# A change to a kernel

A Trainium2 kernel in raw Bass. Each change is traced through the code before it is run; then its result is given, and at the end why.

## The inputs

The reference program's inputs, by name, type and shape:

~~~text
x: float32 [4, 512, 512]
ctx_2048: float32 [4, 1024, 512]
mask_BxS2_bf1: bool [4, 1024]
L0_attn_wq_comp: float32 [512, 128]
L0_attn_wq_up: float32 [128, 2048]
L0_attn_wk: float32 [512, 128]
L0_attn_wv: float32 [512, 128]
L0_attn_q_norm_w: float32 [128]
L0_attn_k_norm_w: float32 [128]
L0_attn_sink_logit: float32 [16]
L0_attn_out_w1: float32 [4, 512, 512]
L0_attn_out_w2: float32 [2048, 512]
L0_xattn_Wq: float32 [512, 512]
L0_xattn_Wk: float32 [512, 128]
L0_xattn_Wv: float32 [512, 128]
L0_xattn_Wo: float32 [512, 512]
L0_ffn_w_gate: float32 [2048, 512]
L0_ffn_w_up: float32 [2048, 512]
L0_ffn_w_down: float32 [512, 2048]
~~~

## The kernel

This version passes the check below. Parts that the changes do not touch are left out, as marked.

~~~python
import concourse.bass as bass
from concourse import mybir
from contextlib import ExitStack
F32 = mybir.dt.float32
F32R = mybir.dt.float32r
BF16 = mybir.dt.bfloat16
U8 = mybir.dt.uint8
U32 = mybir.dt.uint32
ALU = mybir.AluOpType
ACT = mybir.ActivationFunctionType
AXX = mybir.AxisListType.X
P = 128
B, T, D = 4, 512, 512
DC = D // P
TILES = B * T // P
TPB = T // P
H1 = 16
G1 = 4
GROUPS = H1 // G1
STEPS = TILES * GROUPS
SPB = TPB * GROUPS
ROT = 64
# ... lines 23 to 26 left out
FFN_CHUNKS = 24
MAGIC = 1.5 * 2.0 ** 23
EPS_Q = 1e-5
BIG = 1e30
# ... lines 31 to 39 left out
        def sem(name):
            return stack.enter_context(nc.semaphore("x_" + name))
# ... lines 42 to 61 left out
def decoder_layer(nc, ins, out):
# ... lines 63 to 66 left out
    with ExitStack() as stack:
        shared = stack.enter_context(nc.sbuf_tensor("shared", [P, 9216], F32))
# ... lines 69 to 90 left out
def phase_self_attention(nc, x_rows, x1_rows, wq_comp, wq_up, wk, wv, q_norm_w, k_norm_w, sink,
                         w1t, w2, c_rope, c_window, c_ident, shared, w_mean, ident, ident_bf, rows, x1_stored, ffn_w, ffn_quant, ffn_total, fetch):
    with ExitStack() as stack:
        def sb(name, shape, dt=F32):
            return stack.enter_context(nc.sbuf_tensor("a_" + name, shape, dt))
# ... lines 96 to 98 left out
        def sem(name):
            sems.append(stack.enter_context(nc.semaphore("a_" + name)))
            return sems[-1]
# ... lines 102 to 104 left out
        window = sb("window", [P, 4 * P])
# ... lines 106 to 117 left out
        f_abs = shared[:, 0:4096].rearrange("p (s n) -> p s n", s=4)
        f_raw = shared[:, 4096:6144].rearrange("p (s n) -> p s n", s=2)
        f_quant = shared[:, 6144:8192].bitcast(BF16).rearrange("p (s n) -> p s n", s=4)
        f_part = sb("f_part", [P, FFN_CHUNKS])
# ... lines 122 to 125 left out
        f_clip = sb("f_clip", [P, 1])
        w12_hi = sb("w12_hi", [P, H1, D], F32R)
        w12_lo = sb("w12_lo", [P, H1, D], F32R)
# ... lines 129 to 137 stand in the diff
        mv = sb("mv", [P, 2])
        ln_var = sb("ln_var", [P, 1])
        ln_rstd = sb("ln_rstd", [P, 1])
# ... lines 141 to 147 left out
        k_ss = sb("k_ss", [P, 2])
        k_r = sb("k_r", [P, 1])
        qcT_hi = sb("qcT_hi", [P, 2, P], F32R)
# ... lines 151 to 159 stand in the diff
        qT_hi = sb("qT_hi", [P, 2, G1, P], F32R)
        qT_lo = sb("qT_lo", [P, 2, G1, P], F32R)
        s_max = sb("s_max", [P, 2, G1])
        neg_max = sb("neg_max", [P, 2, G1])
        sink_arg = sb("sink_arg", [P, 2, G1])
        sink_exp = sb("sink_exp", [P, 2, G1])
# ... lines 166 to 173 stand in the diff
        ps_pT = ps("ps_pT")
        ps_qT = ps("ps_qT")
        ps_a = ps("ps_a")
        ps_out = ps("ps_out")
        ps_front = ps("ps_front")
# ... lines 179 to 189 left out
        proj_made, v_ready, qck_ready = (
            sem(n) for n in ("proj_made", "v_ready", "qck_ready"))
# ... lines 192 to 196 left out
            sem(n) for n in ("up_made", "q_ready", "q_sq_ready", "q_ss_ready", "q_eps_ready", "q_r_ready", "neg_r_ready"))
        q_mul_ready, q_rope_ready = sem("q_mul_ready"), sem("q_rope_ready")
        qT_made, qT_hi_ready, qT_lo_ready = sem("qT_made"), sem("qT_hi_ready"), sem("qT_lo_ready")
# ... lines 200 to 206 stand in the diff
        f_raw_in = [sem(f"f_raw_in{j}") for j in range(2)]
        f_stored = [sem(f"f_stored{j}") for j in range(4)]
        f_sum_out, f_all_in = sem("f_sum_out"), sem("f_all_in")
        f_part_ready, f_sum_ready, f_total_ready, f_mean_ready, f_scale_ready = (
            sem(n) for n in ("f_part_ready", "f_sum_ready", "f_total_ready", "f_mean_ready", "f_scale_ready"))
        f_round_ready, f_clip_ready, f_quant_ready = (sem(n) for n in ("f_round_ready", "f_clip_ready", "f_quant_ready"))
        CS = range(-9, STEPS + 3)
        def blocks(t):
            n4 = t % TPB
# ... lines 216 to 221 stand in the diff
            return range(4) if c == -8 else range(2 * (c + 9), 2 * (c + 9) + 2) if -8 < c < -1 else []
        def merge_bank(m):
            return (ps_s[:, 0:2, :].rearrange("p a n -> p (a n)"), ps_s[:, 2:4, :].rearrange("p a n -> p (a n)"), ps_pT[:, :], ps_qT[:, :])[m % 4]
# ... lines 225 to 236 left out
        def raw_part(m):
            at = rows[:, m - 5, :] if m >= 5 else work[:, m * 512:(m + 1) * 512]
# ... lines 239 to 242 left out
        def _(sp):
# ... lines 244 to 266 left out
            def load_abs(k):
                if k == 0:
                    sp.wait_ge(w12_made, H1)
                if k >= 4:
                    sp.wait_ge(f_part_ready, k - 3)
                sp.dma_start(chunk_view(f_abs[:, k % 4, :], k), ffn_source(k)).then_inc(f_abs_in[k % 4], 16)
# ... lines 273 to 287 left out
            for c in range(STEPS + 3):
# ... lines 289 to 298 left out
                if c == 52:
                    for j in range(4):
                        sp.wait_ge(f_stored[j], 16 * (FFN_CHUNKS // 4))
                    sp.wait_ge(f_part_ready, FFN_CHUNKS)
# ... lines 303 to 313 left out
        def _(act):
            act.dma_start(ident[:, :], c_ident).then_inc(const_in, 16)
            act.dma_start(rope[:, :, :, :], c_rope.rearrange("(j p) a c -> p j a c", p=P)).then_inc(const_in, 16)
            act.dma_start(window[:, :], c_window).then_inc(const_in, 16)
# ... lines 318 to 323 left out
            act.activation(ident_r[:, :], ident[:, :], ACT.Copy).then_inc(round_ready, 1)
            act.activation(ident_bf[:, :], ident[:, :], ACT.Copy).then_inc(round_ready, 1)
            act.activation(window_r[:, :], window[:, P:2 * P], ACT.Copy, scale=-1.0).then_inc(round_ready, 1)
            def split_part(m):
                act.wait_ge(part_in[m], 16)
                act.activation(parts[m][1], raw_part(m), ACT.Copy).then_inc(part_hi_ready, 1)
            for c in CS:
                for m in {-7: (0, 1, 2), -4: (3, 4), -3: (5, 6)}.get(c, ()):
                    split_part(m)
                t = tile_of(c, 6)
                if t is not None:
                    act.wait_ge(hT_made, t + 1)
                    act.activation(hT_hi[:, :, :], ps_front[:, :].rearrange("p (a b) -> p a b", a=DC), ACT.Copy)\
                        .then_inc(hT_hi_ready, 1)
                t = tile_of(c, 5)
                if t is not None:
                    act.wait_ge(proj_made, t + 1)
# ... lines 341 to 349 stand in the diff
                if t is not None:
                    act.wait_ge(k_r_ready, t + 1)
                    act.wait_ge(k_w_ready, t + 1)
                    act.activation(qck[:, P:], qck[:, P:], ACT.Copy, scale=k_r[:, :]).then_inc(k_hat_ready, 1)
                t = tile_of(c, 3)
                if t is not None:
                    act.wait_ge(qckT_made, t + 1)
                    act.activation(qcT_hi[:, t % 2, :], ps_front[:, 0:P], ACT.Copy).then_inc(qckT_hi_ready, 1)
                    if t >= 4:
                        act.wait_ge(scores_made, 4 * (t - 2))
                    act.activation(kT_hi[:, t % TPB * P:t % TPB * P + P], ps_front[:, P:2 * P], ACT.Copy).then_inc(qckT_hi_ready, 1)
                for m in merged_heads(c):
                    act.wait_ge(w12_made, m + 1)
                    act.activation(w12_hi[:, m, :], merge_bank(m), ACT.Copy).then_inc(w12_hi_ready, 1)
                if 0 <= c - 24 < FFN_CHUNKS:
# ... lines 365 to 367 left out
                    act.activation(f_raw[:, k % 2, :], f_raw[:, k % 2, :], ACT.Copy, scale=f_scale[:, k // 8:k // 8 + 1], bias=MAGIC)\
                        .then_inc(f_round_ready, 1)
                if 0 <= c - 2 < STEPS:
                    k = c - 2
                    act.wait_ge(a_made, k + 1)
                    act.activation(aT_hi[:, k % 2, :], ps_a[:, :], ACT.Copy).then_inc(aT_hi_ready, 1)
                if 0 <= c + 1 < STEPS:
                    k = c + 1
                    act.wait_ge(qT_made, k + 1)
                    act.activation(qT_hi[:, k % 2], ps_qT[:, :].rearrange("p (a b) -> p a b", a=G1), ACT.Copy).then_inc(qT_hi_ready, 1)
                if 0 <= c < STEPS:
                    act.wait_ge(neg_max_ready, 4 * c + 4)
                    if c >= 2:
                        act.wait_ge(pT_made, c - 1)
                        act.wait_ge(den_ready, c - 1)
                    for j in range(G1):
                        act.activation(p[:, c % 2, j, :], ps_s[:, j, 0:P], ACT.Exp, scale=q_r[:, c % 4, j:j + 1],
# ... lines 385 to 390 stand in the diff
                    if k >= 4:
                        act.wait_ge(f_stored[k % 4], 16 * (k // 4))
                    act.activation(f_quant[:, k % 4, :], f_raw[:, k % 2, :], ACT.Relu, scale=-1.0, bias=f_clip[:, :])\
                        .then_inc(f_clip_ready, 1)
                t = tile_of(c, 8)
                if t is not None:
# ... lines 397 to 401 left out
                if 0 <= c + 3 < STEPS:
# ... lines 403 to 406 left out
                    act.activation(q[:, k % 2], ps_up[:, :].rearrange("p (a b) -> p a b", a=G1), ACT.Copy).then_inc(q_ready, 1)
        @block.vector
        def _(dve):
# ... lines 410 to 412 left out
            dve.tensor_tensor(out=qk_w[:, :], in0=norm_w[:, 0, :], in1=norm_w[:, 1, :], op=ALU.mult).then_inc(const_ready, 1)
            dve.tensor_scalar(neg_sinks[:, :], sinks[:, :], -1.0, None, ALU.mult).then_inc(const_ready, 1)
            dve.wait_ge(const_ready, 4)
            def split_part(m):
                dve.wait_ge(part_hi_ready, m + 1)
                dve.tensor_tensor(out=parts[m][2], in0=raw_part(m), in1=parts[m][1].bitcast(F32), op=ALU.subtract)\
                    .then_inc(part_lo_ready, 1)
            for c in CS:
                t = tile_of(c, 9)
                if t is not None:
# ... lines 423 to 427 left out
                    dve.tensor_scalar(ln_var[:, :], mv[:, 1:2], EPS_LN, None, ALU.add).then_inc(var_ready, 1)
                t = tile_of(c, 8)
                if t is not None:
                    dve.wait_ge(rstd_ready, t + 1)
                    dve.tensor_scalar(ln_bias[:, :], mv[:, 0:1], ln_rstd[:, :], -1.0, ALU.mult, ALU.mult).then_inc(bias_ready, 1)
                for m in {-7: (0, 1, 2), -4: (3, 4), -3: (5, 6)}.get(c, ()):
                    split_part(m)
                if 0 <= c - 25 < FFN_CHUNKS:
                    k = c - 25
                    dve.wait_ge(f_clip_ready, k + 1)
                    dve.tensor_scalar(f_quant[:, k % 4, :], f_quant[:, k % 4, :], 2.0, 1.0, ALU.min, ALU.subtract).then_inc(f_quant_ready, 1)
                t = tile_of(c, 6)
                if t is not None:
                    dve.wait_ge(hT_hi_ready, t + 1)
                    dve.tensor_tensor(out=hT_lo[:, :, :], in0=ps_front[:, :].rearrange("p (a b) -> p a b", a=DC),
                                      in1=hT_hi[:, :, :].bitcast(F32), op=ALU.subtract).then_inc(hT_lo_ready, 1)
                t = tile_of(c, 5)
                if t is not None:
                    dve.wait_ge(k_ss_ready, t + 1)
                    dve.tensor_scalar(k_ss[:, 1:2], k_ss[:, 0:1], 1.0 / P, EPS_RMS, ALU.mult, ALU.add).then_inc(k_eps_ready, 1)
                t = tile_of(c, 3)
                if t is not None:
                    dve.wait_ge(qckT_hi_ready, 2 * t + 2)
                    dve.tensor_tensor(out=qcT_lo[:, t % 2, :], in0=ps_front[:, 0:P], in1=qcT_hi[:, t % 2, :].bitcast(F32),
                                      op=ALU.subtract).then_inc(qckT_lo_ready, 1)
                    cols = slice(t % TPB * P, t % TPB * P + P)
                    dve.tensor_tensor(out=kT_lo[:, cols], in0=ps_front[:, P:2 * P], in1=kT_hi[:, cols].bitcast(F32),
                                      op=ALU.subtract).then_inc(qckT_lo_ready, 1)
                if c % 4 == 2 and 0 <= (c - 6) // 4 < TILES:
# ... lines 457 to 460 left out
                    dve.tensor_tensor(out=x1[:, t % 2, :], in0=ps_out[:, :], in1=xt[:, t % XR1, :], op=ALU.add).then_inc(x1_ready, 1)
                for m in merged_heads(c):
                    dve.wait_ge(w12_hi_ready, m + 1)
                    dve.tensor_tensor(out=w12_lo[:, m, :], in0=merge_bank(m), in1=w12_hi[:, m, :].bitcast(F32), op=ALU.subtract)\
                        .then_inc(w12_lo_ready, 1)
                if 0 <= c < STEPS:
                    g = c % 4
                    dve.wait_ge(scores_made, c + 1)
                    if len(blocks(c // 4)) == 2:
                        dve.copy_predicated(ps_s[:, :, 0:P], own_place, ps_s[:, :, P:2 * P]).then_inc(placed, 1)
                        dve.wait_ge(placed, two_blocks(c + 1))
                    dve.tensor_reduce(out=s_max[:, c % 2, :], in_=ps_s[:, :, 0:P], axis=AXX, op=ALU.max).then_inc(s_max_ready, 1)
                    dve.wait_ge(s_max_ready, c + 1)
                    dve.wait_ge(neg_r_ready, c + 1)
                    for j in range(G1):
                        dve.tensor_scalar(neg_max[:, c % 2, j:j + 1], s_max[:, c % 2, j:j + 1], neg_r[:, c % 4, j:j + 1],
                                          neg_sinks[:, G1 * g + j:G1 * g + j + 1], ALU.mult, ALU.min).then_inc(neg_max_ready, 1)
                if 0 <= c - 2 < STEPS:
                    k = c - 2
                    dve.wait_ge(aT_hi_ready, k + 1)
                    dve.tensor_tensor(out=aT_lo[:, k % 2, :], in0=ps_a[:, :], in1=aT_hi[:, k % 2, :].bitcast(F32), op=ALU.subtract)\
                        .then_inc(aT_lo_ready, 1)
                if 0 <= c + 1 < STEPS:
                    k = c + 1
                    dve.wait_ge(q_r_ready, k + 1)
                    dve.tensor_scalar(neg_r[:, k % 4, :], q_r[:, k % 4, :], -1.0, None, ALU.mult).then_inc(neg_r_ready, 1)
# ... lines 487 to 512 stand in the diff
                        dve.tensor_reduce(out=f_sum[:, m:m + 1], in_=f_part[:, 8 * m:8 * m + 8], axis=AXX, op=ALU.add).then_inc(f_sum_ready, 1)
                    if c in (14, 22, 30):
                        m = c // 8 - 1
                        dve.wait_ge(f_all_in, 16 * (m + 1))
                        dve.tensor_reduce(out=f_total[:, m:m + 1], in_=f_all[:, m, :], axis=AXX, op=ALU.add).then_inc(f_total_ready, 1)
                        dve.wait_ge(f_total_ready, m + 1)
                        dve.tensor_scalar(w_mean[:, m:m + 1], f_total[:, m:m + 1], 1.0 / (D * F), EPS_Q, ALU.mult, ALU.max)\
                            .then_inc(f_mean_ready, 1)
                        dve.wait_ge(f_mean_ready, m + 1)
                        dve.reciprocal(f_scale[:, m:m + 1], w_mean[:, m:m + 1]).then_inc(f_scale_ready, 1)
# ... lines 523 to 528 stand in the diff
            pool.wait_ge(const_in, 96)
            def rotate(x, tmp, n4, heads, mul_ready, count, rope_ready):
                cos = rope[:, n4, 0:2, :].rearrange("p a c -> p (a c)").unsqueeze(1).to_broadcast([P, heads, ROT])
                nsin = rope[:, n4, 2:3, :].to_broadcast([P, heads, 32])
                psin = rope[:, n4, 3:4, :].to_broadcast([P, heads, 32])
                pool.tensor_tensor(out=tmp[:, :, 0, :], in0=x[:, :, 0:ROT], in1=cos, op=ALU.mult).then_inc(mul_ready, 1)
                pool.tensor_tensor(out=tmp[:, :, 1, 0:32], in0=x[:, :, 32:64], in1=nsin, op=ALU.mult).then_inc(mul_ready, 1)
                pool.tensor_tensor(out=tmp[:, :, 1, 32:64], in0=x[:, :, 0:32], in1=psin, op=ALU.mult).then_inc(mul_ready, 1)
                pool.wait_ge(mul_ready, count)
                pool.tensor_tensor(out=x[:, :, 0:ROT], in0=tmp[:, :, 0, :], in1=tmp[:, :, 1, :], op=ALU.add).then_inc(rope_ready, 1)
            for c in CS:
                t = tile_of(c, 9)
                if t is not None:
                    pool.wait_ge(var_ready, t + 1)
                    pool.tensor_tensor(out=ln_rstd[:, :], in0=ln_var[:, :], in1=half_neg[:, 0:1], op=ALU.pow).then_inc(rstd_ready, 1)
                if 0 <= c + 2 < STEPS:
# ... lines 545 to 548 left out
                    pool.tensor_tensor(out=q_sq[:, :, :], in0=q[:, k % 2], in1=q[:, k % 2], op=ALU.mult).then_inc(q_sq_ready, 1)
                    pool.wait_ge(q_sq_ready, k + 1)
                    rotate(q[:, k % 2], q_t, (k // 4) % TPB, G1, q_mul_ready, 3 * k + 3, q_rope_ready)
                t = tile_of(c, 5)
                if t is not None:
                    pool.wait_ge(k_ss_ready, t + 1)
                    rotate(qck[:, P:].unsqueeze(1), k_t[:, :, :].unsqueeze(1), t % TPB, 1, k_mul_ready, 3 * t + 3, k_rope_ready)
# ... lines 556 to 558 left out
                    pool.tensor_tensor(out=qck[:, P:], in0=qck[:, P:], in1=qk_w[:, :], op=ALU.mult).then_inc(k_w_ready, 1)
                if 0 <= c < STEPS:
                    g = c % 4
                    pool.wait_ge(neg_max_ready, 4 * c + 4)
                    pool.tensor_tensor(out=sink_arg[:, c % 2, :], in0=neg_max[:, c % 2, :], in1=sinks[:, G1 * g:G1 * g + G1],
                                       op=ALU.add).then_inc(sink_arg_ready, 1)
                    pool.wait_ge(sink_exp_ready, c + 1)
                    pool.wait_ge(exp_ready, 4 * c + 4)
                    pool.tensor_tensor(out=den[:, c % 2, :], in0=row_sum[:, c % 2, :], in1=sink_exp[:, c % 2, :], op=ALU.add)\
                        .then_inc(den_ready, 1)
                    pool.wait_ge(inv_ready, c + 1)
                    pool.tensor_tensor(out=p[:, c % 2, :, :], in0=p[:, c % 2, :, :],
                                       in1=inv_den[:, c % 2, :].unsqueeze(2).to_broadcast([P, G1, P]), op=ALU.mult).then_inc(p_ready, 1)
                if 0 <= c + 2 < STEPS:
# ... lines 573 to 578 stand in the diff
                pe.matmul(out_ap, hi, rhs_hi, start=start, stop=False)
                pe.matmul(out_ap, hi, rhs_lo, start=False, stop=False)
                return pe.matmul(out_ap, lo, rhs_hi, start=False, stop=stop)
            def front_bank_free(c):
                for s in range(c, c - 5, -1):
                    t = tile_of(s, 7)
                    if t is not None:
                        pe.wait_ge(hT_lo_ready, t + 1)
                        return
                    t = tile_of(s, 6)
                    if t is not None:
                        pe.wait_ge(v_ready, t + 1)
                        pe.wait_ge(qck_ready, t + 1)
                        return
                    t = tile_of(s, 4)
                    if t is not None:
                        pe.wait_ge(qckT_lo_ready, 2 * t + 2)
                        return
            for c in CS:
# ... lines 598 to 616 left out
                if 0 <= c < STEPS:
                    t, g = divmod(c, 4)
                    blk = blocks(t)
                    w = P * len(blk)
                    keys = slice(blk[0] * P, blk[0] * P + w)
# ... lines 622 to 628 left out
                    if len(blk) == 1:
                        for j in range(0, G1, 2):
                            pe.matmul(ps_s[:, j:j + 2, 0:w], ident_r[:, :], window_r[:, :].unsqueeze(1).to_broadcast([P, 2, w]),
                                      start=True, stop=False)
                    for j in range(G1):
                        last = three(ps_s[:, j, 0:w], qT_hi[:, c % 2, j, :], qT_lo[:, c % 2, j, :], kT_hi[:, keys], kT_lo[:, keys],
                                     len(blk) == 2, len(blk) == 2 or j % 2 == 1)
                    last.then_inc(scores_made, 1)
# ... lines 637 to 649 stand in the diff
                    pe.wait_ge(q_rope_ready, k + 1)
                    if k:
                        pe.wait_ge(qT_lo_ready, k)
# ... lines 653 to 655 left out
                        last = pe.transpose(ps_qT[:, j * P:(j + 1) * P], q[:, k % 2, j, :], ident[:, :])
                    last.then_inc(qT_made, 1)
                if 0 <= c - 1 < STEPS:
# ... lines 659 to 667 stand in the diff
                if 0 <= c + 3 < STEPS:
                    k = c + 3
                    t, g = divmod(k, 4)
# ... lines 671 to 677 left out
                    three(ps_up[:, :], qcT_hi[:, t % 2, :], qcT_lo[:, t % 2, :], up_hi[:, cols], up_lo[:, cols], True, True)\
                        .then_inc(up_made, 1)
                t = tile_of(c, 7)
                if t is not None:
                    pe.wait_ge(h_ready, t + 1)
                    front_bank_free(c - 1)
                    for a in range(DC):
                        last = pe.transpose(ps_front[:, a * P:(a + 1) * P], h[:, a * P:(a + 1) * P], ident[:, :])
                    last.then_inc(hT_made, 1)
                t = tile_of(c, 6)
                if t is not None:
# ... lines 689 to 692 left out
                    for a in range(DC):
                        last = three(ps_front[:, 0:3 * P], hT_hi[:, a, :], hT_lo[:, a, :], w_hi[:, a, :], w_lo[:, a, :],
                                     a == 0, a == DC - 1)
                    last.then_inc(proj_made, 1)
                t = tile_of(c, 4)
                if t is not None:
                    pe.wait_ge(k_hat_ready, t + 1)
                    front_bank_free(c - 1)
                    for a in range(2):
                        last = pe.transpose(ps_front[:, a * P:(a + 1) * P], qck[:, a * P:(a + 1) * P], ident[:, :])
                    last.then_inc(qckT_made, 1)
                if 0 <= c - 2 < STEPS:
# ... lines 705 to 709 left out
                    for j in range(G1):
                        hh, cols = G1 * g + j, slice(j * P, (j + 1) * P)
                        last = three(ps_out[:, :], aT_hi[:, k % 2, cols], aT_lo[:, k % 2, cols], w12_hi[:, hh, :], w12_lo[:, hh, :],
# ... lines 713 to 717 left out
S = 1024
KB = S // P
MASKED = 2.0 ** 127
HEADS = B * HX
ROWS = 3 * DH
def phase_cross_attention(nc, x1_rows, x2_rows, ctx_t, mask, wo, c_slopes, c_slope_cols, c_key_rows, c_max_rows, shared, ident, rows, x1_stored,
                          x2_stored, fetch, ffn_quant, ffn_in, ffn_x, ffn_x_in, hq_first, first_max):
    with ExitStack() as stack:
        def sb(name, shape, dt=F32):
            return stack.enter_context(nc.sbuf_tensor("x_" + name, shape, dt))
# ... lines 728 to 730 left out
        def sem(name):
            sems.append(stack.enter_context(nc.semaphore("x_" + name)))
            return sems[-1]
# ... lines 734 to 768 left out
        ps_a = ps("ps_a", (P, 2, 512))
# ... lines 770 to 950 left out
        def _(act):
# ... lines 952 to 967 left out
            def evacuate(name, i, b):
                act.wait_ge(job_made, jobs_until(name, i, b))
                if name == "K":
# ... lines 971 to 973 left out
                    act.activation(k_hi[:, i * 512:(i + 1) * 512], ps_j[:, :], ACT.Copy).then_inc(job_hi_ready, 1)
                if name == "Q":
# ... lines 976 to 979 left out
                    act.activation(q_hi[:, :], ps_j[:, :], ACT.Copy, scale=QSCALE).then_inc(job_hi_ready, 1)
                if name == "V":
                    if b >= 2:
                        act.wait_ge(pv_done, 4 * HX * (b - 1))
                    act.activation(V[:, b % 2, 4 * i:4 * i + 4, :, 0:DH], ps_j[:, :].rearrange("p (t g d) -> p t g d", g=GX, d=DH),
                                   ACT.Copy).then_inc(job_hi_ready, 1)
            def first_k(i):
                act.wait_ge(first_k_made, i + 1)
                act.activation(k_hi[:, i * 512:(i + 1) * 512], ps_b[:, i, :], ACT.Copy).then_inc(first_k_hi_ready, 1)
            def key_rows_of(groups):
                act.activation(K[ROWS:ROWS + 7, groups, :], key_rows[ROWS:ROWS + 7, :].unsqueeze(1).broadcast_to(
                    [7, groups.stop - groups.start, S]), ACT.Copy).then_inc(k_rows_ready, 1)
# ... lines 992 to 1002 left out
            def first_q_hi(i):
                act.wait_ge(first_q_made, i + 1)
                act.activation(q_stage(i, 0)[0], (ps_j[:, :], ps_x[:, :])[i], ACT.Copy, scale=QSCALE).then_inc(first_q_hi_ready, 1)
            act.wait_ge(first_q_made, 1)
            for j in range(2):
                act.activation(Q[0:DH, j, :], ps_j[j * DH:(j + 1) * DH, :], ACT.Copy, scale=QSCALE).then_inc(first_heads_hi_ready, 1)
            for j in range(2):
                act.wait_ge(first_heads_hi_ready, j + 1)
                act.activation(Q[DH:2 * DH, j, :], Q[0:DH, j, :].bitcast(F32), ACT.Copy).then_inc(first_heads_dup_ready, 1)
# ... lines 1012 to 1015 left out
            for c, r in UNITS:
                v, b = 4 * c + r, c // HX
                work = 0 <= c < HEADS
# ... lines 1019 to 1039 left out
                if r == 3 and c >= 1:
# ... lines 1041 to 1044 left out
                    act.activation(pv_lo, ps_o[k % 2][DH:2 * DH, :], ACT.Copy).then_inc(o_copied, 1)
# ... lines 1046 to 1049 left out
                if (c, r) == (HEADS, 0):
                    act.wait_ge(first_max_ready, 3)
                    act.activation(first_row, first_row, ACT.Copy, scale=first_max[:, 2:3], bias=MAGIC).then_inc(first_round_ready, 1)
# ... lines 1053 to 1055 left out
                if work:
# ... lines 1057 to 1061 left out
                    act.activation(p_hi[:, r], p[:, v % 3], ACT.Copy).then_inc(hi_ready, 1)
        @block.vector
        def _(dve):
# ... lines 1065 to 1078 left out
            def first_mask_to_row():
                dve.wait_ge(mask_in, 16)
                for j in range(2):
                    dve.tensor_scalar(mask_row[32 * j:32 * j + 1, :], mask_u8[32 * j:32 * j + 1, j * 512:(j + 1) * 512],
                                       MASKED, MASKED, ALU.mult, ALU.subtract).then_inc(mask_ready, 1)
            def valid(b):
                dve.wait_ge(mask_in, 16 * (b + 1))
                dve.tensor_reduce(out=any_valid[:, b % 2:b % 2 + 1], in_=mask_u8[:, :], axis=AXX, op=ALU.max).then_inc(valid_ready, 1)
            def evacuate(name, i, b):
# ... lines 1088 to 1094 left out
                if name == "Q":
                    dve.wait_ge(job_hi_ready, highs_until[(name, i, b)])
                    dve.scalar_tensor_tensor(out=q_lo[:, :], in0=ps_j[:, :], scalar=QSCALE, in1=q_hi[:, :].bitcast(F32),
                                             op0=ALU.mult, op1=ALU.subtract).then_inc(job_read, 1)
                if name == "V":
                    dve.wait_ge(job_hi_ready, highs_until[(name, i, b)])
                    at = V[:, b % 2, 4 * i:4 * i + 4, :, :]
                    dve.tensor_tensor(out=at[:, :, :, DH:2 * DH],
                                      in0=ps_j[:, :].rearrange("p (t g d) -> p t g d", g=GX, d=DH),
                                      in1=at[:, :, :, 0:DH].bitcast(F32), op=ALU.subtract).then_inc(job_read, 1)
                if name == "out":
                    residual(ps_j, TPB * b + i)
            def residual(bank, k):
                dve.wait_ge(res_in[k % 3], 16 * (k // 3 + 1))
                dve.tensor_tensor(out=x1t[:, k % 3, :], in0=bank[:, :], in1=x1t[:, k % 3, :], op=ALU.add).then_inc(job_read, 1)
            def last_residual(bank, i):
# ... lines 1111 to 1115 left out
                dve.tensor_tensor(out=last_rows(i), in0=bank, in1=last_rows(i), op=ALU.add).then_inc(job_read, 1)
# ... lines 1117 to 1159 left out
            def first_q_lo(i):
                hi, lo = q_stage(i, 0)
                dve.wait_ge(first_q_hi_ready, i + 1)
                dve.scalar_tensor_tensor(out=lo, in0=(ps_j[:, :], ps_x[:, :])[i], scalar=QSCALE, in1=hi.bitcast(F32),
                                         op0=ALU.mult, op1=ALU.subtract).then_inc(first_q_ready, 1)
            dve.wait_ge(first_q_made, 1)
            for j in range(2):
                dve.wait_ge(first_heads_hi_ready, j + 1)
                dve.scalar_tensor_tensor(out=Q[2 * DH:3 * DH, j, :], in0=ps_j[j * DH:(j + 1) * DH, :], scalar=QSCALE,
                                         in1=Q[0:DH, j, :].bitcast(F32), op0=ALU.mult, op1=ALU.subtract).then_inc(first_heads_lo_ready, 1)
            first_q_lo(0)
            for c, r in UNITS:
# ... lines 1172 to 1186 left out
                if r == 2 and 0 <= c + 1 < HEADS:
                    dve.wait_ge(max_made, c + 2)
                    dve.tensor_tensor(out=Q[ROWS:ROWS + 7, (c + 1) % HX, :].rearrange("a (j n) -> a j n", j=TPB),
                                      in0=ps_x[0:7, 0:P].unsqueeze(1).to_broadcast([7, TPB, P]),
                                      in1=max_places.rearrange("a (j n) -> a j n", j=TPB), op=ALU.mult).then_inc(max_row_ready, 1)
# ... lines 1192 to 1204 left out
                if (c, r) == (HEADS - 1, 1):
                    dve.wait_ge(first_rstd_ready, 1)
                    dve.tensor_scalar(ln_bias[:, 0:1], mv[:, 0, 0:1], ln_rstd[:, 0:1], -1.0, ALU.mult, ALU.mult).then_inc(first_bias_ready, 1)
                if (c, r) == (HEADS - 1, 3):
# ... lines 1209 to 1212 left out
                    dve.tensor_scalar(first_max[:, 1:2], first_max[:, 0:1], EPS_Q, 1.0 / QB, ALU.max, ALU.mult).then_inc(first_max_ready, 1)
# ... lines 1214 to 1230 left out
        def _(pool):
            def deviations(b):
                pool.wait_ge(mv_ready, TPB * (b + 1))
                pool.tensor_tensor(out=ln_var[:, :], in0=mv[:, :, 1], in1=eps[:, :], op=ALU.add).then_inc(var_ready, 1)
                pool.wait_ge(var_ready, b + 1)
                pool.tensor_tensor(out=ln_rstd[:, :], in0=ln_var[:, :], in1=half_neg[:, :], op=ALU.pow).then_inc(rstd_ready, 1)
            def normalise(G):
# ... lines 1238 to 1241 left out
                pool.tensor_tensor(out=aT[:, G % (GX + 1), :], in0=num[:, G % 2, :], in1=den[:, G % 2, :], op=ALU.mult).then_inc(aT_ready, 1)
# ... lines 1243 to 1252 left out
            for c, r in UNITS:
                v, b, hh = 4 * c + r, c // HX, c % HX
                if 0 <= c < HEADS:
# ... lines 1256 to 1260 left out
                    pool.tensor_tensor(out=p_lo[:, v % 3], in0=p[:, v % 3], in1=p_hi[:, r].bitcast(F32), op=ALU.subtract).then_inc(lo_ready, 1)
# ... lines 1262 to 1265 left out
                if (c, r) == (HEADS - 1, 0):
                    pool.wait_ge(first_mv_ready, 1)
                    pool.tensor_tensor(out=ln_var[:, 0:1], in0=mv[:, 0, 1:2], in1=eps[:, 0:1], op=ALU.add).then_inc(first_var_ready, 1)
# ... lines 1269 to 1275 left out
            for k in range(TPB):
                cols = slice(k * P, (k + 1) * P)
                pool.wait_ge(inv_ready, 4 * G + k + 1)
                pool.tensor_tensor(out=aT[:, G % (GX + 1), cols], in0=num[:, G % 2, cols], in1=den[:, G % 2, cols], op=ALU.mult).then_inc(aT_ready, 1)
# ... lines 1280 to 1433 left out
def phase_feed_forward(nc, x2_rows, out_rows, c_had, shared, ident, ident_bf, x2_stored, w_mean, ffn_quant, ffn_in, ffn_x, ffn_x_in, hq_first, first_max):
    with ExitStack() as stack:
        def sb(name, shape, dt=F32):
            return stack.enter_context(nc.sbuf_tensor("f_" + name, shape, dt))
# ... lines 1438 to 1440 left out
        def sem(name):
            sems.append(stack.enter_context(nc.semaphore("f_" + name)))
            return sems[-1]
# ... lines 1444 to 1505 left out
        def between_quarters(eng, n, q):
# ... lines 1507 to 1511 left out
            eng.tensor_tensor(out=o[:, :, 0, :], in0=a[:, :, 0, :], in1=a[:, :, 1, :], op=ALU.add).then_inc(fC_ready, 1)
            eng.tensor_tensor(out=o[:, :, 1, :], in0=a[:, :, 0, :], in1=a[:, :, 1, :], op=ALU.subtract).then_inc(fC_ready, 1)
# ... lines 1514 to 1516 left out
            eng.tensor_tensor(out=fA[:, q * 512:(q + 1) * 512], in0=fC[:, 0:512], in1=fC[:, 512:], op=ALU.add).then_inc(fA_ready, 1)
            eng.tensor_tensor(out=fA[:, (q + 1) * 512:(q + 2) * 512], in0=fC[:, 0:512], in1=fC[:, 512:], op=ALU.subtract)\
                .then_inc(fA_ready, 1)
        def between_halves(eng, n, half):
# ... lines 1521 to 1523 left out
            eng.tensor_tensor(out=fB[:, n % 2, half * 1024:(half + 1) * 1024], in0=fA[:, 0:1024], in1=fA[:, 1024:],
                               op=ALU.subtract if half else ALU.add).then_inc(fB_ready, 1)
# ... lines 1526 to 1542 left out
        def _(act):
# ... lines 1544 to 1546 left out
            def quantise(m, half):
                part = zr[:, m % 2, half * 1024:(half + 1) * 1024]
                act.activation(part, part, ACT.Copy, scale=z_max[:, 3:4], bias=MAGIC).then_inc(z_round_ready, 1)
# ... lines 1550 to 1554 left out
            for c in steps:
                i, n = c % 4, c // 4
                if c == 1:
                    act.wait_ge(had_in, 16)
                    act.activation(had[:, :, :], had_raw[:, :, :], ACT.Copy).then_inc(had_ready, 1)
# ... lines 1560 to 1565 left out
                if i == 1 and quarter(c, 13):
# ... lines 1567 to 1570 left out
                    act.activation(zqT[:, 0], ps_q[:, :, :], ACT.Copy, bias=1.0 - QB).then_inc(zqT_ready, 1)
# ... lines 1572 to 1585 left out
                if i == 2 and 1 <= n + 1 < TILES:
# ... lines 1587 to 1589 left out
                    act.activation(hr[:, :], h[:, :], ACT.Copy, scale=h_max[:, 2:3], bias=MAGIC).then_inc(hr_ready, 1)
# ... lines 1591 to 1596 left out
                if quarter(c, 7):
# ... lines 1598 to 1601 left out
                    act.activation(zr[:, m % 2, j * 512:(j + 1) * 512], ps_z[c % 2][:, :], ACT.Copy).then_inc(zr_ready, 1)
# ... lines 1603 to 1608 left out
        def _(dve):
            dve.memset(half_neg[:, :], -0.5).then_inc(const_ready, 1)
            dve.memset(clip_bias[:, :], MAGIC + QB - 1.0).then_inc(const_ready, 1)
            for c in steps:
                i, n = c % 4, c // 4
                if i == 1 and quarter(c, 17):
# ... lines 1615 to 1618 left out
                    dve.scalar_tensor_tensor(out=y_out[:, m % 2, :], in0=ps_d[:, :], scalar=z_deq[:, m % 4:m % 4 + 1],
                                             in1=xt[m % XR], op0=ALU.mult, op1=ALU.add).then_inc(out_ready, 1)
# ... lines 1621 to 1788 left out
def shape_constants():
# ... lines 1790 to 1796 left out
    window = np.concatenate([np.where(j > q, 0, BIG), np.where(j <= q, 0, BIG), j >= q, j < q], axis=1).astype(f)
# ... lines 1798 to 1800 left out
    last = np.arange(S, dtype=f) - (S - 1)
# ... lines 1802 to 1826 left out
~~~

## The check

Each version is built for the chip and then run in the instruction-level simulator with its race detector on. The run must end, and the outputs must be finite and agree with the reference within bounds. A version can fail by a data race, a semaphore race, a deadlock, NaN or inf, wrong values, a read of memory that it has not written, or a refusal by the build. The simulator fills memory that was never written with NaN and refuses most reads of bytes that still belong to an earlier tile.

## Change 1, to the kernel above

~~~diff
--- before.py
+++ after.py
@@ -129,9 +129,11 @@
         work = sb("work", [P, 5 * 512])
         p = work[:, 0:1024].rearrange("p (s j n) -> p s j n", s=2, j=G1)
         own_place = window[:, 0:P].bitcast(U32).unsqueeze(1).to_broadcast([P, G1, P])
-        own_part = window[:, 2 * P:3 * P].unsqueeze(1).to_broadcast([P, G1, P])
         prev_part = window[:, 3 * P:4 * P].unsqueeze(1).to_broadcast([P, G1, P])
         x1 = rows[:, 0:2, :]
+        v = work[:, 1024:1408].rearrange("p (s n) -> p s n", s=3)
+        dv = work[:, 1408:1536]
+        q_t = work[:, 1536:2048].rearrange("p (j a n) -> p j a n", j=G1, a=2)
         q_sq = work[:, 2048:2560].rearrange("p (j n) -> p j n", j=G1)
         xt = sb("xt", [P, XR1, D])
         stats = sb("stats", [P, 6])
@@ -151,9 +153,11 @@
         qcT_lo = sb("qcT_lo", [P, 2, P], F32R)
         kT_hi = sb("kT_hi", [P, TPB * P], F32R)
         kT_lo = sb("kT_lo", [P, TPB * P], F32R)
-        v = sb("v", [P, TPB, P])
+        v_hi = sb("v_hi", [P, 2, P], F32R)
+        v_lo = sb("v_lo", [P, 2, P], F32R)
+        dv_hi = sb("dv_hi", [P, 2, P], F32R)
+        dv_lo = sb("dv_lo", [P, 2, P], F32R)
         q = sb("q", [P, 2, G1, P])
-        q_t = sb("q_t", [P, G1, 2, ROT])
         q_ss = sb("q_ss", [P, 2, G1])
         q_r = sb("q_r", [P, 4, G1])
         neg_r = sb("neg_r", [P, 4, G1])
@@ -166,8 +170,10 @@
         row_sum = sb("row_sum", [P, 2, G1])
         den = sb("den", [P, 2, G1])
         inv_den = sb("inv_den", [P, 2, G1])
-        pT_own = sb("pT_own", [P, G1 * P])
-        pT_prev = sb("pT_prev", [P, G1 * P])
+        pT_hi = sb("pT_hi", [P, G1 * P], F32R)
+        pT_lo = sb("pT_lo", [P, G1 * P], F32R)
+        pT_prev_hi = sb("pT_prev_hi", [P, G1 * P], F32R)
+        pT_prev_lo = sb("pT_prev_lo", [P, G1 * P], F32R)
         aT_hi = sb("aT_hi", [P, 2, G1 * P], F32R)
         aT_lo = sb("aT_lo", [P, 2, G1 * P], F32R)
         ps_s = ps("ps_s", (P, G1, 256))
@@ -200,7 +206,10 @@
         scores_made, s_max_ready, neg_max_ready = sem("scores_made"), sem("s_max_ready"), sem("neg_max_ready")
         sink_arg_ready, sink_exp_ready, exp_ready, den_ready, inv_ready, p_ready = (
             sem(n) for n in ("sink_arg_ready", "sink_exp_ready", "exp_ready", "den_ready", "inv_ready", "p_ready"))
-        placed, pT_made, pT_own_ready, pT_prev_ready = (sem(n) for n in ("placed", "pT_made", "pT_own_ready", "pT_prev_ready"))
+        placed, pT_made, pT_hi_ready, pT_lo_ready, pT_prev_hi_ready, pT_prev_lo_ready = (
+            sem(n) for n in ("placed", "pT_made", "pT_hi_ready", "pT_lo_ready", "pT_prev_hi_ready", "pT_prev_lo_ready"))
+        v_hi_ready, v_lo_ready, dv_ready, dv_hi_ready, dv_lo_ready = (
+            sem(n) for n in ("v_hi_ready", "v_lo_ready", "dv_ready", "dv_hi_ready", "dv_lo_ready"))
         a_made, aT_hi_ready, aT_lo_ready = sem("a_made"), sem("aT_hi_ready"), sem("aT_lo_ready")
         out_made, x1_ready = sem("out_made"), sem("x1_ready")
         f_abs_in = [sem(f"f_abs_in{j}") for j in range(4)]
@@ -216,6 +225,8 @@
             return [n4 - 1, n4] if n4 else [n4]
         def two_blocks(k):
             return SPB // 4 * 3 * (k // SPB) + max(0, k % SPB - GROUPS)
+        def two_block_tiles(t):
+            return t - (t + TPB - 1) // TPB
         def tile_of(c, ahead):
             return (c + ahead) // 4 if (c + ahead) % 4 == 0 and 0 <= (c + ahead) // 4 < TILES else None
         def merged_heads(c):
@@ -341,9 +352,10 @@
                     if t:
                         act.wait_ge(qckT_made, t)
                     act.activation(qck[:, :], ps_front[:, 0:2 * P], ACT.Copy).then_inc(qck_ready, 1)
-                    if t >= 4:
-                        act.wait_ge(a_made, 4 * (t - 2))
-                    act.activation(v[:, t % TPB, :], ps_front[:, 2 * P:3 * P], ACT.Copy).then_inc(v_ready, 1)
+                    if t >= 3:
+                        act.wait_ge(v_lo_ready, t - 2)
+                        act.wait_ge(dv_ready, two_block_tiles(t - 1))
+                    act.activation(v[:, t % 3, :], ps_front[:, 2 * P:3 * P], ACT.Copy).then_inc(v_ready, 1)
                     act.wait_ge(qck_ready, t + 1)
                     act.activation(k_sq[:, :], qck[:, P:], ACT.Square, accum_out=k_ss[:, 0:1]).then_inc(k_ss_ready, 1)
                 t = tile_of(c, 4)
@@ -385,6 +397,25 @@
                                        bias=neg_max[:, c % 2, j:j + 1], accum_out=row_sum[:, c % 2, j:j + 1]).then_inc(exp_ready, 1)
                     act.wait_ge(sink_arg_ready, c + 1)
                     act.activation(sink_exp[:, c % 2, :], sink_arg[:, c % 2, :], ACT.Exp).then_inc(sink_exp_ready, 1)
+                if 0 <= c - 1 < STEPS:
+                    k = c - 1
+                    act.wait_ge(pT_made, k + 1)
+                    if k:
+                        act.wait_ge(a_made, k)
+                    act.activation(pT_hi[:, :], ps_pT[:, :], ACT.Copy).then_inc(pT_hi_ready, 1)
+                t = tile_of(c, 1)
+                if t is not None:
+                    act.wait_ge(v_ready, t + 1)
+                    if t >= 2:
+                        act.wait_ge(a_made, 4 * (t - 1))
+                    act.activation(v_hi[:, t % 2, :], v[:, t % 3, :], ACT.Copy).then_inc(v_hi_ready, 1)
+                t = tile_of(c, 0)
+                if t is not None and t % TPB:
+                    act.wait_ge(dv_ready, two_block_tiles(t + 1))
+                    act.activation(dv_hi[:, t % 2, :], dv[:, :], ACT.Copy).then_inc(dv_hi_ready, 1)
+                if 0 <= c < FFN_CHUNKS:
+                    act.wait_ge(f_abs_in[c % 4], 16 * (c // 4 + 1))
+                    act.activation(f_abs[:, c % 4, :], f_abs[:, c % 4, :], ACT.Abs, accum_out=f_part[:, c:c + 1]).then_inc(f_part_ready, 1)
                 if 0 <= c - 24 < FFN_CHUNKS:
                     k = c - 24
                     act.wait_ge(f_round_ready, k + 1)
@@ -487,26 +518,18 @@
                     dve.wait_ge(qT_hi_ready, k + 1)
                     dve.tensor_tensor(out=qT_lo[:, k % 2], in0=ps_qT[:, :].rearrange("p (a b) -> p a b", a=G1),
                                       in1=qT_hi[:, k % 2].bitcast(F32), op=ALU.subtract).then_inc(qT_lo_ready, 1)
-                if 0 <= c - 1 < STEPS:
+                if 0 <= c - 1 < STEPS and len(blocks((c - 1) // 4)) == 2:
                     k = c - 1
                     dve.wait_ge(pT_made, k + 1)
-                    if k:
-                        dve.wait_ge(a_made, k)
-                    dve.tensor_tensor(out=pT_own[:, :].rearrange("p (a b) -> p a b", a=G1), in0=ps_pT[:, :].rearrange("p (a b) -> p a b", a=G1),
-                                      in1=own_part, op=ALU.mult).then_inc(pT_own_ready, 1)
-                    if len(blocks(k // 4)) == 2:
-                        dve.tensor_tensor(out=pT_prev[:, :].rearrange("p (a b) -> p a b", a=G1), in0=ps_pT[:, :].rearrange("p (a b) -> p a b", a=G1),
-                                          in1=prev_part, op=ALU.mult).then_inc(pT_prev_ready, 1)
+                    dve.wait_ge(a_made, k)
+                    dve.tensor_tensor(out=pT_prev_hi[:, :].rearrange("p (a b) -> p a b", a=G1), in0=ps_pT[:, :].rearrange("p (a b) -> p a b", a=G1),
+                                      in1=prev_part, op=ALU.mult).then_inc(pT_prev_hi_ready, 1)
                 if 0 <= c + 2 < STEPS:
                     k = c + 2
                     dve.wait_ge(q_sq_ready, k + 1)
                     dve.tensor_reduce(out=q_ss[:, k % 2, :], in_=q_sq[:, :, :], axis=AXX, op=ALU.add).then_inc(q_ss_ready, 1)
                     dve.wait_ge(q_ss_ready, k + 1)
                     dve.tensor_scalar(q_ss[:, k % 2, :], q_ss[:, k % 2, :], P * EPS_RMS, None, ALU.add).then_inc(q_eps_ready, 1)
-                    if 0 <= c < FFN_CHUNKS:
-                        dve.wait_ge(f_abs_in[c % 4], 16 * (c // 4 + 1))
-                        dve.tensor_reduce(out=f_part[:, c:c + 1], in_=f_abs[:, c % 4, :], axis=AXX, op=ALU.add,
-                                          apply_absolute_value=True).then_inc(f_part_ready, 1)
                     if c in (8, 16, 24):
                         m = c // 8 - 1
                         dve.wait_ge(f_part_ready, 8 * m + 8)
@@ -523,6 +546,17 @@
                 if 0 <= c < STEPS:
                     dve.wait_ge(den_ready, c + 1)
                     dve.reciprocal(inv_den[:, c % 2, :], den[:, c % 2, :]).then_inc(inv_ready, 1)
+                if 0 <= c - 1 < STEPS:
+                    k = c - 1
+                    dve.wait_ge(pT_hi_ready, k + 1)
+                    if k:
+                        dve.wait_ge(a_made, k)
+                    dve.tensor_tensor(out=pT_lo[:, :], in0=ps_pT[:, :], in1=pT_hi[:, :].bitcast(F32), op=ALU.subtract).then_inc(pT_lo_ready, 1)
+                    if len(blocks(k // 4)) == 2:
+                        dve.wait_ge(pT_lo_ready, k + 1)
+                        dve.tensor_tensor(out=pT_prev_lo[:, :].rearrange("p (a b) -> p a b", a=G1),
+                                          in0=pT_lo[:, :].bitcast(F32).rearrange("p (a b) -> p a b", a=G1),
+                                          in1=prev_part, op=ALU.mult).then_inc(pT_prev_lo_ready, 1)
         @block.gpsimd
         def _(pool):
             pool.wait_ge(const_ready, 4)
@@ -573,6 +607,21 @@
                     k = c + 2
                     pool.wait_ge(q_eps_ready, k + 1)
                     pool.tensor_tensor(out=q_r[:, k % 4, :], in0=q_ss[:, k % 2, :], in1=half_neg[:, :], op=ALU.pow).then_inc(q_r_ready, 1)
+                t = tile_of(c, 1)
+                if t is not None:
+                    if t % TPB:
+                        pool.wait_ge(v_ready, t + 1)
+                        if two_block_tiles(t):
+                            pool.wait_ge(dv_lo_ready, two_block_tiles(t))
+                        pool.tensor_tensor(out=dv[:, :], in0=v[:, (t - 1) % 3, :], in1=v[:, t % 3, :], op=ALU.subtract).then_inc(dv_ready, 1)
+                    pool.wait_ge(v_hi_ready, t + 1)
+                    pool.tensor_tensor(out=v_lo[:, t % 2, :], in0=v[:, t % 3, :], in1=v_hi[:, t % 2, :].bitcast(F32), op=ALU.subtract)\
+                        .then_inc(v_lo_ready, 1)
+                t = tile_of(c, 0)
+                if t is not None and t % TPB:
+                    pool.wait_ge(dv_hi_ready, two_block_tiles(t + 1))
+                    pool.tensor_tensor(out=dv_lo[:, t % 2, :], in0=dv[:, :], in1=dv_hi[:, t % 2, :].bitcast(F32), op=ALU.subtract)\
+                        .then_inc(dv_lo_ready, 1)
         @block.tensor
         def _(pe):
             def three(out_ap, hi, lo, rhs_hi, rhs_lo, start, stop):
@@ -637,13 +686,18 @@
                 if 0 <= c - 2 < STEPS:
                     k = c - 2
                     blk = blocks(k // 4)
-                    pe.wait_ge(pT_own_ready, k + 1)
+                    t = k // 4
+                    pe.wait_ge(pT_lo_ready, k + 1)
                     if k:
                         pe.wait_ge(aT_lo_ready, k)
-                    last = pe.matmul(ps_a[:, :], v[:, blk[-1], :], pT_own[:, :], start=True, stop=len(blk) == 1)
+                    if k % 4 == 0:
+                        pe.wait_ge(v_lo_ready, t + 1)
+                    last = three(ps_a[:, :], v_hi[:, t % 2, :], v_lo[:, t % 2, :], pT_hi[:, :], pT_lo[:, :], True, len(blk) == 1)
                     if len(blk) == 2:
-                        pe.wait_ge(pT_prev_ready, two_blocks(k + 1))
-                        last = pe.matmul(ps_a[:, :], v[:, blk[0], :], pT_prev[:, :], start=False, stop=True)
+                        if k % 4 == 0:
+                            pe.wait_ge(dv_lo_ready, two_block_tiles(t + 1))
+                        pe.wait_ge(pT_prev_lo_ready, two_blocks(k + 1))
+                        last = three(ps_a[:, :], dv_hi[:, t % 2, :], dv_lo[:, t % 2, :], pT_prev_hi[:, :], pT_prev_lo[:, :], False, True)
                     last.then_inc(a_made, 1)
                 if 0 <= c + 1 < STEPS:
                     k = c + 1
@@ -659,9 +713,9 @@
                     k = c - 1
                     pe.wait_ge(p_ready, k + 1)
                     if k:
-                        pe.wait_ge(pT_own_ready, k)
+                        pe.wait_ge(pT_lo_ready, k)
                     if two_blocks(k):
-                        pe.wait_ge(pT_prev_ready, two_blocks(k))
+                        pe.wait_ge(pT_prev_hi_ready, two_blocks(k))
                     for j in range(G1):
                         last = pe.transpose(ps_pT[:, j * P:(j + 1) * P], p[:, k % 2, j, :], ident[:, :])
                     last.then_inc(pT_made, 1)
~~~

### Trace

1. The hunks in order.
   - Buffers: `own_part` goes. `v` (3 slots), `dv` and `q_t` become views of `work` columns 1024:2048.
   - New F32R pairs: `v_hi/lo`, `dv_hi/lo`, `pT_hi/lo`, `pT_prev_hi/lo`. The old `v`, `q_t`, `pT_own`, `pT_prev` go.
   - Semaphores: four pT names, five v/dv names; helper `two_block_tiles`.
   - ACT: new guard on the `v` write; adds `pT_hi`, `v_hi`, `dv_hi` and the Abs sum into `f_part`.
   - DVE: `pT_prev_hi` in the old place, `f_abs` reduction removed, `pT_lo` and `pT_prev_lo` at the end of a trip.
   - Pool: `dv`, `v_lo`, `dv_lo`. PE: two `three` groups into `ps_a`, and new waits before the transposes into `ps_pT`.

2. Arithmetic. The old sum was v_own·own + v_prev·prev. The new one is v_own·pT + (v_prev − v_own)·(pT·prev). As `own_place` merges scores so that each entry of p is one or the other, these are equal. In a one-block tile the 1e30 window makes the excluded exponentials 0, so dropping `own_part` loses nothing. `dv` is `v[(t-1)%3] - v[t%3]`, the right sign. `start` is True only in the first group, and `stop` goes to the last.

3. Aliasing in `work`. Does `v` overwrite raw part 2 (columns 1024:1536) too early? The split of parts 0 to 2 is at c=-7 on ACT and DVE; `v` for t=0 is written at c=-5 after `proj_made` 1. That projection needs `hT_lo`, which DVE issues at c=-6 after its split; PE's full waits are left out. `q_t` covers part 3, split at c=-4, and is first written at c=-2, after `q_sq`, which already overlays part 4. Widths fit: 3·128, 128 and 4·2·64=512. No fault is visible.

4. Slot reuse of `v`. Tile t overwrites tile t-3. Its readers are `v_lo` of t-3 (`v_lo_ready` t-2) and `dv` of t-3 and t-2. At t=3 `two_block_tiles(2)`=2-1=1, which is the `dv` of tile 1, the only reader of v[0] among them. At t=5 `two_block_tiles(4)`=3, covering tiles 1 to 3. At t=15 the value is `two_block_tiles(14)`=14-4=10, tiles up to 13. Both readers are covered; the ACT reader is on the writing queue and `v_lo` follows `v_hi`.

5. `v_hi`, `dv_hi` and `dv`. Slot t%2 was last used by tile t-2, whose last k is 4(t-1)-1; `a_made >= 4*(t-1)` covers it. `v_lo` inherits this through `v_hi_ready`; `dv_hi` is issued after that wait on the same queue. `dv` is rewritten only after `dv_lo_ready` of the previous two-block tile, and `dv_lo` itself waits for `dv_hi`. Closed.

6. Deadlock. At trip c ACT needs `pT_made` c for k=c-1. PE gives that at trip c after `p_ready` c, which Pool makes at trip c-1. `a_made` c-1 needs `pT_lo` of k=c-2, at the end of DVE's trip c-1, after ACT's `pT_hi` of that trip. At c=4t-1 Pool waits for `v_hi`, which ACT reaches after needing only Pool's earlier work of that trip. At c=4t ACT's `dv_hi` uses Pool's `dv` of 4t-1. DVE's reciprocal precedes its `pT_lo`, so Pool is not held. At c=0 ACT's pT block is skipped; at c=STEPS it handles the last k=63. No cycle is seen.

7. `f_part`. ACT takes the chunk after the same `f_abs_in` count, and SP reuses a slot after `f_part_ready` k-3. DVE sums at c=8, 16, 24 after 8, 16, 24 increments, reached by ACT at c=7, 15, 23. In-place absolute values harm no printed reader. SP's trip positions for these loads are left out.

8. Buffers read by PE. `pT_hi` is behind `pT_lo_ready`, since `pT_lo` waits for `pT_hi_ready`. Overwrites wait `a_made` k. Is `pT_prev_hi` ready for the group of k=c-2? PE waits there on `pT_lo_ready` and `pT_prev_lo_ready`, not `pT_prev_hi_ready`. The later increments come from DVE, which the Trainium skill (PSUM) calls a strict FIFO queue, and ACT and Pool results are awaited between. The order is therefore through that queue; it is not by itself taken as the fault.

9. The bank `ps_pT`, readers. ACT: `act.wait_ge(pT_made, k + 1)`, `a_made` k, then `pT_hi` from all of `ps_pT`. DVE: `dve.wait_ge(pT_made, k + 1)`, `dve.wait_ge(a_made, k)`, then `pT_prev_hi` from all of `ps_pT`. For tile 1, k=16, c=17, both are released by `pT_made` 17 and `a_made` 16. Does anything order the two? ACT's earlier waits in the trip are `neg_max_ready`, `den_ready` and `sink_arg_ready`; all precede the DVE read in DVE's order. DVE's earlier waits are `aT_hi_ready`, `q_r_ready` and `qT_hi_ready`, all precede ACT's `pT_hi`. DVE's wait on `pT_hi_ready` stands only later, before `pT_lo`. So neither is ordered after the other, and both cover 128 partitions of one bank.

10. What that pair means. The Trainium skill on PSUM says that ScalarE and VectorE on one bank and quadrant at once raise `PSUM_COLLISION`, reads against reads included. In the old code both readers were DVE, so this pair is new. PE's rewrite of the bank is safe: it waits `pT_lo_ready` k, behind ACT's read, and `pT_prev_hi_ready`.

11. Space and operands. The printed net growth is 12 KiB added less 8 KiB freed, 4 KiB a partition; the total cannot be formed. Pool touches only SBUF, and every `three` has F32R operands of width 128 by 512. Nothing is refused on these lines.

12. Weighing. Values, slots and counts hold. What remains is the unordered pair on `ps_pT` in two-block tiles, first at k=16, both sides waiting on the same count. It is a bank conflict if the detector counts two reads, which the printed lines do not settle. The forecast is a data race by bank conflict, with a pass as the near alternative.

Verdict before the run: it fails with a data race (chance of passing: 45 in 100).

### Result

The version failed with a data race.

~~~text
PsumBankConflict: PSUM bank conflict (core 0): Activation READ(a_ps_pT) and the earlier DVE READ(a_ps_pT) both use PSUM bank 2, partitions 0-31, and nothing orders them: the earlier instruction is DVE instruction #129 and engine Activation is only synchronized with DVE instructions through #125.
Prior Instruction I-2368 : DVE TensorTensor wait:S[a_a_made]>=4 out=[dt.float32r@a_pT_prev_hi_set:[[512, 128], [1, 512]]] in=[dt.float32@a_ps_pT_set:[[512, 128], [1, 512]], dt.float32@a_window_set+384:[[512, 128], [0, 4], [1, 128]]] op=AluOpType.mult  update:S[a_pT_prev_hi_ready]++1
Current Instruction I-522 : ACT Activation wait:S[a_a_made]>=4 out=[dt.float32r@a_pT_hi_set:[[512, 128], [1, 512]]] in=[dt.float32@a_ps_pT_set:[[512, 128], [1, 512]], 0, 1, 0] func=ActivationFunctionType.Copy  update:S[a_pT_hi_ready]++1
~~~

## Trying a fix

Step 9 found this pair: ACT's `pT_hi` and DVE's `pT_prev_hi` both read `ps_pT`. The message's `a_made>=4` puts tile 1 at k=4, c=5, not k=16. ACT is synchronized with DVE only through #125, while `pT_prev_hi` is #129. DVE's read needs a wait on `pT_hi_ready`.

~~~diff
--- before.py
+++ after.py
@@ -521,5 +521,5 @@
                 if 0 <= c - 1 < STEPS and len(blocks((c - 1) // 4)) == 2:
                     k = c - 1
-                    dve.wait_ge(pT_made, k + 1)
+                    dve.wait_ge(pT_hi_ready, k + 1)
                     dve.wait_ge(a_made, k)
                     dve.tensor_tensor(out=pT_prev_hi[:, :].rearrange("p (a b) -> p a b", a=G1), in0=ps_pT[:, :].rearrange("p (a b) -> p a b", a=G1),
~~~

`pT_hi_ready` k+1 follows ACT's read, and ACT itself waited for `pT_made` k+1, so the replaced wait loses nothing. No buffer or semaphore is added. The new risk is a deadlock: ACT's `pT_hi` at trip c needs DVE's `neg_max` of that trip, issued earlier, and PE's `pT_made` c, which rests on DVE's trip c-1. No cycle appears. A hidden fault around the aliased `work` or left-out SP loads remains possible, but a pass is likely. Chance of passing: 85 in 100.

The patched version passed the check.

The run confirms that `dve.wait_ge(pT_hi_ready, k + 1)` orders the two reads of `ps_pT` without deadlock; the patched version was not run on a chip. The patch cures the fault and keeps the whole change. The two reads can no longer overlap, as the rule demands, and DVE's later work of the trip, such as the `q_ss` reduction, now stands behind ACT's `pT_hi`. A wait on ACT's side for `pT_prev_hi_ready` would also order them.

## Why change 1 failed

The rule that decides is the Trainium skill's, on PSUM: accesses by two engines to one bank and quadrant must be ordered, reads against reads included. The shared waits on `pT_made` and `a_made` order each reader after PE, but not the readers against each other. Before the change DVE made both reads, for `pT_own` and `pT_prev`, in one queue. By the same page, overlap on a chip would raise `PSUM_COLLISION` and mostly corrupt the reads; this was not run on a chip.

The trace in hindsight. Steps 9 and 10 decided it. Step 9's "k=16, c=17" and its counts are false, as is step 12's "first at k=16": tile 1 is k=4 to 7, so its first step has c=5, `pT_made` 5 and `a_made` 4. Step 9's list "ACT's earlier waits in the trip are `neg_max_ready`, `den_ready` and `sink_arg_ready`" is short: `pT_made`, `a_made` and `qT_made` are printed too, and at c=5 `qckT_made`. Its list "DVE's earlier waits are `aT_hi_ready`, `q_r_ready` and `qT_hi_ready`" is short as well: `scores_made`, `placed`, `s_max_ready`, `neg_r_ready` and, at c=5, `qckT_hi_ready` are printed before the DVE read. Nor do all three waits of ACT's list stand "in DVE's order": only `neg_max_ready` is raised by DVE, the other two by Pool. None of these orders the pair. Step 11's "every `three` has F32R operands of width 128 by 512" holds for the new groups into `ps_a` but not for every call: the one into `ps_front[:, 0:3 * P]` is 384 columns wide, and the scores are `w`, 128 or 256.

The result settles step 12's doubt whether two reads count: they do. The queue order of step 8 remains in the patched version: PE's group still does not wait on `pT_prev_hi_ready`, and DVE issues `pT_prev_hi` before `pT_lo`. The check passed it so. Steps 3 and 7 leaned on left-out lines.

To carry over. When a change puts accesses to one PSUM bank and quadrant on two engines, as here by moving a read from DVE to ACT, check that a wait or a chain of waits orders them: a shared wait on the producer does not, and reads against reads conflict.
